# A change to a kernel

A Trainium2 kernel in raw Bass. Each change is traced through the code before it is run; then its result is given, and at the end why.

## The inputs

From the reference program:

~~~python
kernel_name = 'mk_adaln_ffn_d1_seqx_r8_26a2a9'
~~~

The reference program's inputs, by name, type and shape:

~~~text
x: float32 [32, 32, 256]
itok_B_0_7: int32 [32]
L0_cond_Wg: float32 [256, 1024]
L0_cond_Wu: float32 [256, 1024]
L0_cond_Wd: float32 [1024, 256]
L0_cond_Ag: float32 [8, 256, 16]
L0_cond_Bg: float32 [8, 16, 1024]
L0_cond_Au: float32 [8, 256, 16]
L0_cond_Bu: float32 [8, 16, 1024]
L0_cond_Ad: float32 [8, 1024, 16]
L0_cond_Bd: float32 [8, 16, 256]
L0_ffn_ln_w: float32 [256]
L0_ffn_ff_ln_w: float32 [256]
L0_ffn_wq: float32 [256, 2048]
L0_ffn_wk: float32 [256, 512]
L0_ffn_wv: float32 [256, 512]
L0_ffn_wo: float32 [2048, 256]
L0_ffn_wg: float32 [256, 16]
L0_ffn_w1: float32 [16, 256, 256]
L0_ffn_w3: float32 [16, 256, 256]
L0_ffn_w2: float32 [16, 256, 256]
~~~

## The kernel

This version passes the check below. Parts that the changes do not touch are left out, as marked.

~~~python
from contextlib import ExitStack
import numpy as np
import concourse.bass as bass
from concourse import mybir
ALU = mybir.AluOpType
ACT = mybir.ActivationFunctionType
F32 = mybir.dt.float32
F32R = mybir.dt.float32r
BF16 = mybir.dt.bfloat16
I32 = mybir.dt.int32
U32 = mybir.dt.uint32
AX = mybir.AxisListType
P = 128
SEQ = 32
D = 256
KD = D // P
T = 1024
NT = T // P
SPT = P // SEQ
GROUP = 512
NG = T // GROUP
TPG = GROUP // P
# ... lines 23 to 29 stand in the diff
QPK = HEADS // KVH
KVP = KVH // 2
HALF = KVH * SPT // 2
QKC = (HEADS + KVH) * HD // GROUP
NE, TOPK = 16, 4
EPS = 1e-5
SCALE = 1.0 / 8.0
WG, WU, BG, BU, WD, AD, MCOLS = 0, 256, 512, 640, 768, 1024, 1152
AG, AU, BD, HCOLS = 0, 256, 512, 768
QCHUNKS = (HEADS + 2 * KVH) * HD // GROUP
OCHUNKS = 4
OPARTS = KVP * QPK // 2
ECOLS = 3 * KD * D
ROW, WT, TOKEN = 276, 256, 272
CAP = T // P
SLOTS = NE * T
TRASH = T
ORDER = (0, 1, 2, 3, 4, 5, 13, 14, 15, 6, 7, 8, 9, 10, 11, 12)
NDYN = (T * TOPK + NE * (P - 1)) // P - NE
NBLK = NE + NDYN
HXR, XSR, YR, NACC = 4, 8, 6, 3
ROWS_DVE = NT - 2
TOP, INDEX, FLOATS, HIT, SEL, LESS, COUNT = 1, 2, 3, 4, 5, 6, 7
W13, W13_LO, WCOLS, W2COLS = 0, KD * 2 * D, KD * 4 * D, KD * D
R_THR, R_TRI, R_BLK, R_OFF = 0, 112, 368, 399
RCOLS = 430
C_COS, C_SIN, C_MASK, C_LN, C_FF, C_EXP, C_EPS, CCOLS = 0, 64, 128, 384, 386, 388, 389, 390
def build(nc, x, seq_adapter, cond_head, cond_w, qkv_w, wo_w, gate_w, expert_w, norms, consts, ff_row, route_tab, out):
    with ExitStack() as ctx:
        cursor = [nc.sbuf_base + 31 & ~31]
        def sb(name, shape, dt=F32):
            size = mybir.dt.size(dt) * int(np.prod(shape[1:]))
            t = nc.alloc_sbuf_tensor_at(name, shape, dt, offset=cursor[0])
            cursor[0] += size + 31 & ~31
            assert cursor[0] <= nc.sbuf_usable_end, (name, cursor[0], nc.sbuf_usable_end)
            return t
        def pair(name, shape):
            return sb(name + "_hi", shape, F32R), sb(name + "_lo", shape, F32R)
        def sem(name):
            return ctx.enter_context(nc.semaphore(name))
        def ps(name, shape):
            return ctx.enter_context(nc.psum_tensor(name, shape, F32))
        resid = sb("resid", [P, NT, D])
        ident = sb("ident", [P, P])
        cst = sb("cst", [P, CCOLS])
        staging_at = cursor[0]
        staging = sb("staging", [P, 2, MCOLS])
        seq_ids = sb("seq_ids", [P, NT * SPT], I32)
        part_id = sb("part_id", [P, 1], I32)
# ... lines 79 to 88 left out
        eidx = sb("eidx", [P, NE], I32)
# ... lines 90 to 107 left out
        fill = sb("fill", [P, ROW])
# ... lines 109 to 146 left out
        after = cursor[0]
# ... lines 148 to 155 left out
        ew_raw = [nc.alloc_sbuf_tensor_at(f"ew_raw{e}", [P, W13_LO], F32, offset=qkv_at + 4 * (e * WCOLS + W13_LO)) for e in range(NE)]
        acc_rows = [nc.alloc_sbuf_tensor_at(f"acc_rows{i}", [P, NT, D], F32, offset=qkv_at + 4 * i * NT * D) for i in range(NACC)]
        cursor[0] = qkv_at + 4 * NE * WCOLS
        msilu = sb("msilu", [P, D])
        mact = sb("mact", [P, 2, D])
        mactT = sb("mactT", [P, KD * P])
        cursor[0] = probs_end
        ew2 = sb("ew2", [P, NE, W2COLS])
        xs = nc.alloc_sbuf_tensor_at("xs", [P, XSR, ROW], F32, offset=staging_at)
        assert XSR * ROW <= 2 * MCOLS
        last_oT = [nc.alloc_sbuf_tensor_at(f"last_oT{i}", [P, QPK, P], F32R, offset=cursor[0] - 4 * W2COLS * (NE - 10) + 4 * QPK * P * i)
                   for i in range(2)]
        y = sb("y", [P, YR, D])
        xsT_hi, xsT_lo = pair("xsT", [P, 2, KD * P])
        parts_at = cursor[0]
        tab = sb("tab", [1, RCOLS])
        ends = sb("ends", [1, NE])
        full = sb("full", [1, NE, CAP - 1])
        more = sb("more", [1, NE])
        earlier = sb("earlier", [1, NE, NE])
        end_blk = sb("end_blk", [1, NE])
        step_row = sb("step_row", [1, NE])
        over = sb("over", [1, NDYN, NE])
        passed = sb("passed", [1, NDYN, NE])
        owner = sb("owner", [1, NDYN])
        row_sum = sb("row_sum", [1, NDYN])
        table_end = cursor[0]
        cursor[0] = parts_at
        w2_hi, w2_lo = pair("w2", [P, 2, W2COLS])
        assert cursor[0] >= table_end
        mactT_hi, mactT_lo = pair("mactT", [P, 2, KD * P])
        blk_rows = sb("blk_rows", [1, NDYN], I32)
        blk_exp = sb("blk_exp", [1, NDYN], I32)
        assert cursor[0] <= nc.sbuf_usable_end
        rows_dram = nc.dram_tensor("moe_rows", (SLOTS + P, ROW), F32, kind="Internal").ap()
        acc_dram = [nc.dram_tensor(f"moe_acc{i}", (T + P, D), F32, kind="Internal").ap() for i in range(NACC)]
        ringA = ps("ringA", [P, 2, GROUP])
        ringT = ps("ringT", [P, 2, GROUP])
        wide = ps("wide", [P, 4, GROUP])
        gu = [(ringA[:, 0, :], ringA[:, 1, :]), (ringT[:, 0, :], ringT[:, 1, :])]
        x_in = sem("x_in")
        cst_in = sem("cst_in")
        ids_in = sem("ids_in")
        ident_zero, ident_done = sem("ident_zero"), sem("ident_done")
        powers_set = sem("powers_set")
        mask_step, mask_done = sem("mask_step"), sem("mask_done")
# ... lines 202 to 207 stand in the diff
        xa_full, xa_masked = sem("xa_full"), sem("xa_masked")
        xa_hi_done, xa_lo_done = sem("xa_hi_done"), sem("xa_lo_done")
        da_masked, da_hi_done, da_lo_done = sem("da_masked"), sem("da_hi_done"), sem("da_lo_done")
        silu_done = sem("silu_done")
        act_done, act_zero = sem("act_done"), sem("act_zero")
        act_hi_done = sem("act_hi_done")
        act_lo_done = sem("act_lo_done")
        act_used = sem("act_used")
        c_full = sem("c_full")
        meansq1_done, shifted1_done, rstd1_done = sem("meansq1_done"), sem("shifted1_done"), sem("rstd1_done")
        h_ready = sem("h_ready")
        h2_ready, ff_done, last_rows, wg_scaled = sem("h2_ready"), sem("ff_done"), sem("last_rows"), sem("wg_scaled")
        kl_full = sem("kl_full")
        hT_hi_done, hT_lo_done = sem("hT_hi_done"), sem("hT_lo_done")
        h2T_hi_done, h2T_lo_done = sem("h2T_hi_done"), sem("h2T_lo_done")
        qk_full, qk_read, qk_roped = sem("qk_full"), sem("qk_read"), sem("qk_roped")
        kT_zero, blocks_zero, v_spread = sem("kT_zero"), sem("blocks_zero"), sem("v_spread")
        v_full, v_hi_done, v_lo_done = sem("v_full"), sem("v_hi_done"), sem("v_lo_done")
        qkT_full, qkT_hi_done, qkT_lo_done = sem("qkT_full"), sem("qkT_hi_done"), sem("qkT_lo_done")
        s_full, z_masked, zmax_done, z_shifted = sem("s_full"), sem("z_masked"), sem("zmax_done"), sem("z_shifted")
        prob_done, zsum_done, zinv_done = sem("prob_done"), sem("zsum_done"), sem("zinv_done")
        pT_full, pT_hi_done, pT_lo_done = sem("pT_full"), sem("pT_hi_done"), sem("pT_lo_done")
        o_full, o_normed = sem("o_full"), sem("o_normed")
        oT_full, oT_hi_done, oT_lo_done = sem("oT_full"), sem("oT_hi_done"), sem("oT_lo_done")
        y_full, x1_done = sem("y_full"), sem("x1_done")
        meansq2_done, shifted2_done, rstd2_done = sem("meansq2_done"), sem("shifted2_done"), sem("rstd2_done")
        eidx_done, eidx_f_done = sem("eidx_done"), sem("eidx_f_done")
        route_ready, fill_ready, fill_out, ffw_in, tab_in = (sem(n) for n in ("route_ready", "fill_ready", "fill_out", "ffw_in", "tab_in"))
        acc_set, id_set = sem("acc_set"), sem("id_set")
        FILLS, ACC_SETS = 9, NACC + 1
        logit_full, logit_read = sem("logit_full"), sem("logit_read")
        hit_step = sem("hit_step")
        exp_done = sem("exp_done")
        ginv_done = sem("ginv_done")
        rank_full, placed_done, gates_done = sem("rank_full"), sem("placed_done"), sem("gates_done")
        slot_done = sem("slot_done")
        hx_out = [sem(f"hx_out{i}") for i in range(HXR)]
        ends_full, ends_done = sem("ends_full"), sem("ends_done")
        tab_step, tab_done = sem("tab_step"), sem("tab_done")
        ew_in = [sem(f"ew_in{i}") for i in range(4 + (NE - 4) // 2)]
        ew_hi_done, ew_lo_done = sem("ew_hi_done"), sem("ew_lo_done")
        xs_in = [sem(f"xs_in{i}") for i in range(XSR)]
        xsT_full, xsT_hi_done, xsT_lo_done = sem("xsT_full"), sem("xsT_hi_done"), sem("xsT_lo_done")
        m_full, m_silu, m_act = sem("m_full"), sem("m_silu"), sem("m_act")
        mT_full, mT_done = sem("mT_full"), sem("mT_done")
        mT_hi_done, w2_hi_done, w2_lo_done = sem("mT_hi_done"), sem("w2_hi_done"), sem("w2_lo_done")
        d_full, y_done = sem("d_full"), sem("y_done")
        y_out = [sem(f"y_out{i}") for i in range(NACC)]
        acc_in = [sem(f"acc_in{i}") for i in range(NACC * NT // 2)]
        acc_summed = sem("acc_summed")
        out_rows, out_done = sem("out_rows"), sem("out_done")
        x_dram = x.rearrange("b s d -> (b s) d").rearrange("(t p) d -> p t d", p=P)
        out_dram = out.rearrange("b s d -> (b s) d").rearrange("(t p) d -> p t d", p=P)
        chunks = [(cond_head, head_hi[:, :], head_lo[:, :])]
        chunks += [(cond_w[:, m, :], cw_hi[:, m, :], cw_lo[:, m, :]) for m in range(MH)]
        FIRST_QKV = len(chunks)
        chunks += [(qkv_w[:, c, :], qkvw_hi[:, c, :, :].rearrange("p k n -> p (k n)"),
                    qkvw_lo[:, c, :, :].rearrange("p k n -> p (k n)")) for c in range(QCHUNKS)]
        FIRST_WO = len(chunks)
        per = KVP * QPK // OCHUNKS
        chunks += [(wo_w[:, c * per:(c + 1) * per, :].rearrange("p k n -> p (k n)"),
                    wo_hi[:, c * per:(c + 1) * per, :].rearrange("p k n -> p (k n)"),
                    wo_lo[:, c * per:(c + 1) * per, :].rearrange("p k n -> p (k n)"))
                   for c in range(OCHUNKS)]
        chunks += [(gate_w, wg_hi[:, :, :].rearrange("p k n -> p (k n)"),
                    wg_lo[:, :, :].rearrange("p k n -> p (k n)"))]
        assert len(chunks) == NCH
        def wait(eng, semaphore, value):
# ... lines 276 to 281 stand in the diff
            return gu[0][k] if g == 0 else wide[:, 3, :]
        def xa_bank(g, i):
            return gu[1][i] if g == 0 else wide[:, 3, :]
        def attn_bank(t):
            return wide[:, 3, D:2 * D] if isinstance(t, int) and t == 0 else ringT[:, 1, D:2 * D]
        def kl_bank(moe):
            return wide[:, 3 - (moe - (NT - 2)), :] if isinstance(moe, int) and moe >= NT - 2 else ringT[:, 1, :]
        logit_bank, rank_bank = ringA[:, 1, 0:NE], ringA[:, 1, D:D + NE]
        ends_bank = wide[:, 0, 0:NE]
        last_y = wide[:, 0, 0:D]
        gu_bank = [ringT[:, i, :] for i in range(2)]
        down_bank = [wide[:, i, 0:D] for i in range(2)]
        xs_bank = [wide[:, 2 + i, 0:KD * P] for i in range(2)]
        act_bank = [ringA[:, i, 0:KD * P] for i in range(2)]
        def turned(c, part, qT):
            if c > 0:
                return [(qT[:, c - 1, :, :].rearrange("p s (g q) -> p g s q", g=QPK),
                         ringT[:, c % 2, :].rearrange("p (g s q) -> p g s q", g=QPK, s=SPT))]
            bank = ringT[:, 0, :].rearrange("p (a s k) -> p a s k", a=KVP, s=SPT)
            rows = [slice(j * HD, (j + 1) * HD) for j in range(2)]
            return [(kT_blk[row, :, :, part, j, :], bank[row, :, :, :]) for j, row in enumerate(rows)]
        def oT_heads(t, a, part):
            if isinstance(t, int) and t == NT - 1 and a == KVP - 1:
                return last_oT[part][:, :, :]
            return (oT_hi, oT_lo)[part][:, a * QPK:(a + 1) * QPK, :]
        def o_turned(t, a, part):
            return (oT_heads(t, a, part).rearrange("p g (s q) -> p g s q", s=SPT),
                    ringT[:, a % 2, :].rearrange("p (s g q) -> p g s q", s=SPT, g=QPK))
        def lo_part(lo, full, hi):
            return dict(out=lo, in0=full, in1=hi.bitcast(F32), op=ALU.subtract)
        block = ctx.enter_context(nc.Block())
        @block.sync
        def _(sp):
            def raw(n, src, cols):
                wait(sp, lo_done, n - 1)
                sp.dma_start(staging[:, n % 2, 0:cols], src).then_inc(raw_in[n % 2], 16)
            sp.dma_start(x_rows[:, :, :], x_dram[:, 0:TPG, :]).then_inc(x_in, 16)
            raw(0, chunks[0][0], chunks[0][1].shape[-1])
            raw(1, chunks[1][0], chunks[1][1].shape[-1])
            sp.dma_start(seq_ids[:, :], seq_adapter.partition_broadcast(P)).then_inc(ids_in, 16)
            sp.dma_start(cst[:, 0:C_LN], consts).then_inc(cst_in, 16)
            sp.dma_start(cst[:, C_LN:C_EXP], norms).then_inc(cst_in, 16)
            for n in range(2, FIRST_WO + 2):
                raw(n, chunks[n][0], chunks[n][1].shape[-1])
                if n == 3:
                    sp.wait_ge(xT_full, KD)
                    sp.dma_start(x_rows[:, :, :], x_dram[:, TPG:NT, :]).then_inc(x_in, 16)
            sp.wait_ge(fill_ready, 2)
            for i in range(FILLS):
                rows = slice(16 * i * P, min(16 * (i + 1) * P, SLOTS + P))
                n = (rows.stop - rows.start) // P
                sp.dma_start(rows_dram[rows, :].rearrange("(n p) c -> p n c", p=P),
                             fill[:, :].unsqueeze(1).broadcast_to([P, n, ROW])).then_inc(fill_out, 16)
            sp.dma_start(acc_dram[0][T:T + P, :], fill[:, 0:D]).then_inc(acc_set, 16)
            sp.dma_start(acc_dram[0][0:T, :], x.rearrange("b s d -> (b s) d")).then_inc(acc_set, 16)
            for i in range(1, len(acc_dram)):
                sp.dma_start(acc_dram[i].rearrange("(n p) d -> p n d", p=P),
                             fill[:, 0:D].unsqueeze(1).broadcast_to([P, NT + 1, D])).then_inc(acc_set, 16)
# ... lines 340 to 348 left out
            for n in range(FIRST_WO + 2, FIRST_WO + OCHUNKS):
                raw(n, chunks[n][0], chunks[n][1].shape[-1])
            spread_v(1)
            raw(NCH - 1, chunks[NCH - 1][0], chunks[NCH - 1][1].shape[-1])
# ... lines 353 to 360 left out
                sp.dma_start(ew2[:, e, :], expert_w[e, :, W13_LO:]).then_inc(ew_in[load_sem(i)], 16)
            sp.wait_ge(v_full, NT)
            sp.wait_ge(qkT_full, QKC * NT)
            for i in range(6):
                expert_in(i)
            sp.wait_ge(o_full, NT)
            for i in range(6, 8):
                expert_in(i)
            sp.wait_ge(oT_full, KVP * NT)
            expert_in(8)
            sp.wait_ge(y_full, NT)
            sp.dma_start(tab[:, :], route_tab).then_inc(tab_in, 16)
            for i in range(9, 13):
                expert_in(i)
            def rows_in(b):
                if b >= XSR:
                    old = b - XSR
                    sp.wait_ge(y_out[old % NACC], 16 * (old // NACC + 1))
                if b < NE:
                    src = rows_dram[ORDER[b] * T:ORDER[b] * T + P, :]
                else:
                    row = sp.value_load(blk_rows[0:1, b - NE:b - NE + 1], min_val=0, max_val=SLOTS)
                    src = rows_dram[bass.ds(row, P), :]
                sp.dma_start(xs[:, b % XSR, :], src).then_inc(xs_in[b % XSR], 16)
            for i in range(HXR):
                sp.wait_ge(hx_out[i], 16 * TOPK * NT // HXR)
            for b in range(NBLK):
                if b == NE:
                    sp.wait_ge(tab_done, 2)
                rows_in(b)
                if b == XSR - 1:
                    sp.wait_ge(ends_full, 1)
                    for i in range(13, NE):
                        expert_in(i)
            sp.wait_ge(m_full, NBLK)
            acc_tiles = [a.rearrange("(t p) d -> p t d", p=P) for a in acc_dram]
            for i, b in enumerate(range(NBLK - NACC, NBLK)):
                a = b % NACC
                sp.wait_ge(y_out[a], 16 * (b // NACC + 1))
                for h in range(NT // 2):
                    tiles = slice(2 * h, 2 * h + 2)
                    sp.dma_start(acc_rows[a][:, tiles, :], acc_tiles[a][:, tiles, :]).then_inc(acc_in[i * NT // 2 + h], 16)
            for h in range(NT // 2):
                sp.wait_ge(out_rows, h + 1)
                sp.dma_start(out_dram[:, 2 * h:2 * h + 2, :], acc_rows[a][:, 2 * h:2 * h + 2, :]).then_inc(out_done, 16)
            sp.wait_ge(out_done, 16 * (NT // 2))
        @block.gpsimd
# ... lines 408 to 429 stand in the diff
                split(n)
                if n == 2:
                    pool.wait_ge(fill_ready, 1)
                    pool.iota(fill[:, TOKEN:ROW].bitcast(I32), pattern=[[0, ROW - TOKEN]], base=TRASH, channel_multiplier=1
                              ).then_inc(fill_ready, 1)
                if n + 2 < FIRST_WO:
                    load_hi(n + 2)
            def row_scales(g):
                cols = slice(g * TPG, (g + 1) * TPG)
                pool.wait_ge(meansq1_done, TPG * (g + 1))
                pool.tensor_scalar(shifted1[:, cols], meansq1[:, cols], EPS, None, ALU.add).then_inc(shifted1_done, 1)
                pool.wait_ge(shifted1_done, g + 1)
                pool.tensor_tensor(rstd1[:, cols], shifted1[:, cols],
                                   cst[:, C_EXP:C_EXP + 1].broadcast_to([P, TPG]), ALU.pow).then_inc(rstd1_done, 1)
            pool.wait_ge(powers_set, 2)
            row_scales(0)
            pool.wait_ge(rstd1_done, 1)
            def attention_rows(t):
                wait(pool, kl_full, t)
                pool.tensor_tensor(hrow[:, 0, :], resid[:, t, :], rstd1[:, bass.ds(t, 1)].broadcast_to([P, D]),
                                   ALU.mult).then_inc(h_ready, 1)
            def rope_add(t, c):
                pool.wait_ge(qk_read, QKC * t + c + 1)
                wait(pool, qkT_full, QKC * t)
                cos = qc[:, c % 2, :].rearrange("p (h f d) -> p h f d", f=2, d=HD // 2)
                sin = qs[:, c % 2, :].rearrange("p (h f d) -> p h f d", f=2, d=HD // 2)
                rot = qr[:, c, :].rearrange("p (h f d) -> p h f d", f=2, d=HD // 2)
                for f in range(2):
                    last = pool.tensor_tensor(rot[:, :, f, :], cos[:, :, f, :], sin[:, :, 1 - f, :], ALU.add)
                last.then_inc(qk_roped, 1)
            def shift(t, half):
                pool.wait_ge(zmax_done, 2 * t + half + 1)
                zv = z[:, half * 2:half * 2 + 2, :, :].rearrange("p a n k -> p (a n) k")
                pool.tensor_tensor(zv, zv, zmax[:, half * HALF:(half + 1) * HALF].unsqueeze(2).broadcast_to([P, HALF, SEQ]),
                                   ALU.subtract).then_inc(z_shifted, 1)
            def moe_rows(t):
                if t == 0:
                    pool.wait_ge(ffw_in, 16)
                if t >= HXR:
                    pool.wait_ge(hx_out[t % HXR], 16 * TOPK * (t // HXR))
                pool.iota(hx[:, t % HXR, TOKEN:ROW].bitcast(I32), pattern=[[0, ROW - TOKEN]], base=t * P, channel_multiplier=1
                          ).then_inc(id_set, 1)
                pool.wait_ge(x1_done, t + 1)
                if t < ROWS_DVE:
                    pool.tensor_tensor(hx[:, t % HXR, 0:D], resid[:, t, :], ffw[:, :], ALU.mult).then_inc(ff_done, 1)
                pool.wait_ge(meansq2_done, t + 1)
                pool.tensor_tensor(shifted2[:, t:t + 1], meansq2[:, t:t + 1], cst[:, C_EPS:C_EPS + 1], ALU.add).then_inc(shifted2_done, 1)
                pool.wait_ge(shifted2_done, t + 1)
                pool.tensor_tensor(rstd2[:, t:t + 1], shifted2[:, t:t + 1], cst[:, C_EXP:C_EXP + 1], ALU.pow).then_inc(rstd2_done, 1)
                if t < ROWS_DVE:
                    pool.wait_ge(rstd2_done, t + 1)
                    pool.wait_ge(ff_done, t + 1)
                    pool.tensor_tensor(hx[:, t % HXR, 0:D], hx[:, t % HXR, 0:D], rstd2[:, t:t + 1].broadcast_to([P, D]),
                                       ALU.mult).then_inc(h2_ready, 1)
            def scatter(m, k):
# ... lines 485 to 514 left out
            pool.affine_select(out=below_diag[:, :], in_=below_diag[:, :], compare_op=ALU.is_gt, fill=0.0,
                               base=0, pattern=[[1, P]], channel_multiplier=-1).then_inc(route_ready, 1)
            pool.tensor_scalar(before_[:, 0, :], eidx[:, :], float(T // P), None, ALU.mult).then_inc(route_ready, 1)
            def attend(t, moe=True, rows=True, attn=True, wo=False):
# ... lines 519 to 522 left out
                if wo:
                    for c in range(OCHUNKS):
                        load_hi(FIRST_WO + c)
                for half in range(2):
                    shift(t, half)
                if attn:
                    for c in range(QKC):
                        rope_add(t + 1, c)
                        if wo and c in (0, 2):
                            split(FIRST_WO + c // 2)
# ... lines 533 to 538 left out
            for n in range(FIRST_WO + 2, NCH - 1):
# ... lines 540 to 542 left out
            pool.wait_ge(raw_in[n % 2], 16 * (n // 2 + 1))
            pool.tensor_tensor(wg_f[:, :, :], staging[:, n % 2, 0:KD * NE].rearrange("p (k n) -> p k n", k=KD),
                               cst[:, C_FF:C_FF + KD].unsqueeze(2).broadcast_to([P, KD, NE]), ALU.mult).then_inc(wg_scaled, 1)
# ... lines 546 to 580 left out
        def _(act_e):
            def copy(out, in_, scale=None):
                if scale is None:
                    return act_e.activation(out, in_, ACT.Copy)
                return act_e.activation(out, in_, ACT.Copy, scale=scale)
            def x_hi(g, k):
                act_e.wait_ge(xT_full, KD * g + k + 1)
                copy(xT[g][0][:, k, :], xT_bank(g, k)).then_inc(xT_hi_done, 1)
            def xa_hi(g, i):
                act_e.wait_ge(xa_masked, 2 * g + i + 1)
                copy(xa_parts[g][0][:, i, :], xa[:, i, :]).then_inc(xa_hi_done, 1)
            def down_a_hi(g):
                act_e.wait_ge(da_masked, g + 1)
                copy(da_hi[:, :], xa[:, 1, :]).then_inc(da_hi_done, 1)
            def hidden(s):
# ... lines 596 to 600 left out
                copy(act_hi[:, s % 2, :], act[:, s % 2, :]).then_inc(act_hi_done, 1)
            def rows_out(g):
                act_e.wait_ge(c_full, g + 1)
                for i in range(TPG):
                    rows = wide[:, i // 2, (i % 2) * D:(i % 2 + 1) * D]
                    copy(resid[:, g * TPG + i, :], rows)
# ... lines 607 to 609 left out
            def kl_hi(moe, attn):
                if moe is not None:
                    wait(act_e, logit_full, moe)
                    copy(h2T_hi[:, :, :].rearrange("p k n -> p (k n)"), kl_bank(moe)[:, 0:KD * P]).then_inc(h2T_hi_done, 1)
                if attn is not None:
                    for k in range(KD):
                        last = copy(hT_hi[:, k, :], attn_bank(attn)[:, k * P:(k + 1) * P],
                                    cst[:, C_LN + k:C_LN + k + 1])
                    last.then_inc(hT_hi_done, 1)
            def v_part(t):
                act_e.wait_ge(v_full, t + 1)
                wait(act_e, v_spread, 16 * SPT * t)
                copy(v[:, 0, :], ringA[:, 1, :]).then_inc(v_hi_done, 1)
            def residual_square(t):
                act_e.wait_ge(x1_done, t + 1)
                act_e.wait_ge(meansq1_done, NT) if isinstance(t, int) and t == 0 else wait(act_e, meansq2_done, t)
                act_e.activation(squares[:, :], resid[:, t, :], ACT.Square, scale=D ** -0.5,
                                 accum_out=meansq2[:, t:t + 1]).then_inc(meansq2_done, 1)
            def turned_hi(t, chunks_):
                for c in chunks_:
                    act_e.wait_ge(qkT_full, QKC * t + c + 1)
                    for dst, src in turned(c, 0, qT_hi):
                        last = copy(dst, src)
                    last.then_inc(qkT_hi_done, 1)
            def outputs_hi(t, a):
                act_e.wait_ge(oT_full, KVP * t + a + 1)
                copy(*o_turned(t, a, 0)).then_inc(oT_hi_done, 1)
            def exponentials(t):
                for half in range(2):
                    act_e.wait_ge(z_shifted, 2 * t + half + 1)
                    zv = z[:, half * 2:half * 2 + 2, :, :].rearrange("p a n k -> p (a n k)")
                    act_e.activation(zv, zv, ACT.Exp).then_inc(prob_done, 1)
            def probs_hi(t, j):
                act_e.wait_ge(pT_full, 2 * t + j + 1)
                copy(pT_hi[:, j * 4:(j + 1) * 4, :].rearrange("p a n -> p (a n)"), ringT[:, j, :]).then_inc(pT_hi_done, 1)
            def gates_exp(m):
                act_e.wait_ge(hit_step, COUNT * m + LESS)
                act_e.wait_ge(rstd2_done, m + 1)
                if m == 0:
                    act_e.wait_ge(fill_out, 16 * FILLS)
                    act_e.wait_ge(acc_set, 16 * ACC_SETS)
                act_e.activation(ex[:, m, NE:NE + TOPK], ex[:, m, NE:NE + TOPK], ACT.Exp, scale=rstd2[:, m:m + 1],
                                 accum_out=gsum[:, m:m + 1]).then_inc(exp_done, 1)
                act_e.activation(ex[:, m, 0:NE], ex[:, m, 0:NE], ACT.Exp, scale=rstd2[:, m:m + 1]).then_inc(exp_done, 1)
            def attend(t, before=True, moe=True, rows=True):
                if moe:
                    residual_square(t - 2)
                if before:
                    for a in range(1, KVP):
                        outputs_hi(t - 1, a)
                exponentials(t)
                for j in range(2):
                    probs_hi(t, j)
                if t >= 3:
                    gates_exp(t - 3)
                first_turned = 1 if before else 2
                turned_hi(t + 1, range(first_turned))
                v_part(t + 1)
                turned_hi(t + 1, range(first_turned, QKC))
                if rows or moe:
# ... lines 670 to 679 stand in the diff
                    x_hi(1, s - X_STEP)
                elif XA_STEP <= s < XA_STEP + 2:
                    xa_hi(1, s - XA_STEP)
                elif s % MH == 0 and s > 0:
                    down_a_hi(s // MH - 1)
                elif s == MH + 1:
                    rows_out(0)
                elif s == ROWS_STEP:
                    act_e.wait_ge(cst_in, 32)
                    act_e.wait_ge(kl_full, 1)
                    kl_hi(None, 0)
            down_a_hi(1)
            rows_out(1)
            act_e.wait_ge(meansq1_done, NT)
            act_e.wait_ge(kT_zero, 1)
            v_part(0)
            turned_hi(0, range(QKC))
            act_e.wait_ge(kl_full, 2)
            kl_hi(None, 1)
            attend(0, before=False, moe=False)
            attend(1, moe=False)
            attend(2)
            for t in range(3, NT - 2):
                attend(t)
            attend(NT - 2, rows=False)
            def expert_hi(i):
                e = ORDER[i]
                act_e.wait_ge(ew_in[load_sem(i)], 32 if i < 4 else 64)
                copy(ew[:, e, W13:W13_LO], ew_raw[e][:, :]).then_inc(ew_hi_done, 1)
            t = NT - 1
            residual_square(t - 2)
            outputs_hi(t - 1, 1)
            expert_hi(0)
            for a in range(2, KVP):
                outputs_hi(t - 1, a)
            exponentials(t)
            for j in range(2):
                probs_hi(t, j)
            gates_exp(t - 3)
            expert_hi(1)
            act_e.wait_ge(kl_full, NT + 2)
            kl_hi(t - 2, None)
            gates_exp(t - 2)
            outputs_hi(t, 0)
            outputs_hi(t, 1)
            act_e.wait_ge(kl_full, NT + 3)
            kl_hi(t - 1, None)
            outputs_hi(t, 2)
            outputs_hi(t, 3)
# ... lines 729 to 736 left out
            copy(hx[:, t % HXR, 0:D], hx[:, t % HXR, 0:D], rstd2[:, t:t + 1]).then_inc(last_rows, 1)
# ... lines 738 to 740 left out
            copy(ends[:, :], ends_bank[0:1, :]).then_inc(ends_done, 1)
            def rows_hi(b):
                act_e.wait_ge(xsT_full, b + 1)
                wait(act_e, m_full, b - 1)
                copy(xsT_hi[:, b % 2, :], xs_bank[b % 2]).then_inc(xsT_hi_done, 1)
            def silu(b):
                act_e.wait_ge(m_full, b + 1)
                wait(act_e, m_act, b)
                act_e.activation(msilu[:, :], gu_bank[b % 2][:, 0:D], ACT.Silu).then_inc(m_silu, 1)
            def expert_of(b):
                return ORDER[b] if b < NE else act_e.value_load(blk_exp[0:1, b - NE:b - NE + 1], min_val=0, max_val=NE - 1)
            def act_turned_hi(b):
                act_e.wait_ge(mT_full, b + 1)
                wait(act_e, d_full, b - 1)
                copy(mactT_hi[:, b % 2, :], act_bank[b % 2]).then_inc(mT_hi_done, 1)
            def weights_hi(b, e):
                wait(act_e, d_full, b - 1)
                copy(w2_hi[:, b % 2, :], ew2[:, bass.ds(e, 1), :].rearrange("p o n -> p (o n)")).then_inc(w2_hi_done, 1)
            def scaled(b, e):
                act_e.wait_ge(d_full, b + 1)
                if b >= YR:
                    act_e.wait_ge(y_out[(b - YR) % NACC], 16 * ((b - YR) // NACC + 1))
                if b < NE:
                    g = xs[:, b % XSR, WT + e:WT + e + 1]
                else:
                    g = xs[:, b % XSR, bass.ds(e + WT, 1)]
                copy(y[:, b % YR, :], down_bank[b % 2], g).then_inc(y_done, 1)
            rows_hi(0)
            of_block = {b: ORDER[b] for b in range(NE)}
            for b in range(NBLK + 3):
                if b + 1 < NBLK:
                    rows_hi(b + 1)
                if NE + 2 <= b < NBLK + 2:
                    act_turned_hi(b - 2)
                if b >= 3:
                    scaled(b - 3, of_block[b - 3])
                if NE + 1 <= b < NBLK + 1:
                    weights_hi(b - 1, of_block[b - 1])
                if b == NE:
                    act_e.wait_ge(tab_done, 2)
                if NE <= b < NBLK:
                    of_block[b] = expert_of(b)
                if b + 3 < NE:
                    expert_hi(b + 3)
                if b < NBLK:
                    silu(b)
        @block.vector
        def _(dve):
# ... lines 789 to 795 stand in the diff
                dve.tensor_tensor(**lo_part(xT[g][1][:, k, :], xT_bank(g, k), xT[g][0][:, k, :])).then_inc(xT_lo_done, 1)
            dve.memset(act[:, 0, :], 0.0).then_inc(act_zero, 1)
            x_low(0, 0)
            first_split(0)
            x_low(0, 1)
            dve.wait_ge(ids_in, 16)
            dve.wait_ge(mask_step, 1)
            dve.tensor_copy(part_f[:, :], part_id[:, :]).then_inc(mask_done, 1)
            dve.wait_ge(mask_done, 1)
            dve.tensor_scalar(row_off[:, :], seq_ids[:, :], -float(RANK), part_f[:, 0:1], ALU.mult, ALU.add).then_inc(mask_done, 1)
            dve.wait_ge(mask_done, 2)
            dve.tensor_scalar(below[:, :], row_off[:, :], RANK - 0.5, None, ALU.is_le).then_inc(mask_done, 1)
            dve.wait_ge(mask_done, 3)
            dve.scalar_tensor_tensor(out=amask[:, :], in0=row_off[:, :], scalar=0.0, in1=below[:, :],
                                     op0=ALU.is_ge, op1=ALU.mult).then_inc(mask_done, 1)
            dve.wait_ge(mask_done, 4)
            dve.wait_ge(eidx_done, 1)
            dve.tensor_copy(eidx_f[:, :], eidx[:, :]).then_inc(eidx_f_done, 1)
            first_split(1)
            def masked(dst, g, src):
                picked = amask[:, g * TPG * SPT:(g + 1) * TPG * SPT].unsqueeze(2).broadcast_to([P, TPG * SPT, SEQ])
                return dve.tensor_tensor(dst.rearrange("p (s n) -> p s n", n=SEQ), src.rearrange("p (s n) -> p s n", n=SEQ),
                                         picked, ALU.mult)
            def xa_mask(g, i):
                dve.wait_ge(xa_full, 2 * g + i + 1)
                masked(xa[:, i, :], g, xa_bank(g, i)).then_inc(xa_masked, 1)
            def xa_low(g, i):
                dve.wait_ge(xa_hi_done, 2 * g + i + 1)
                dve.tensor_tensor(**lo_part(xa_parts[g][1][:, i, :], xa[:, i, :], xa_parts[g][0][:, i, :])).then_inc(xa_lo_done, 1)
            def down_a(g):
                dve.wait_ge(act_used, MH * (g + 1))
                wait(dve, meansq1_done, TPG * g)
                masked(xa[:, 1, :], g, wide[:, 2, :]).then_inc(da_masked, 1)
                dve.wait_ge(da_hi_done, g + 1)
                dve.tensor_tensor(**lo_part(da_lo[:, :], xa[:, 1, :], da_hi[:, :])).then_inc(da_lo_done, 1)
            def hidden(s):
                dve.wait_ge(silu_done, s + 1)
                dve.tensor_tensor(act[:, s % 2, :], silu_g[:, s % 2, :], gu[s % 2][1], ALU.mult).then_inc(act_done, 1)
                dve.wait_ge(act_hi_done, s + 1)
                dve.tensor_tensor(**lo_part(act_lo[:, s % 2, :], act[:, s % 2, :], act_hi[:, s % 2, :])).then_inc(act_lo_done, 1)
            def kl_lo(moe, attn):
                if moe is not None:
                    dve.tensor_tensor(**lo_part(h2T_lo[:, :, :].rearrange("p k n -> p (k n)"), kl_bank(moe)[:, 0:KD * P],
                                                h2T_hi[:, :, :].rearrange("p k n -> p (k n)"))).then_inc(h2T_lo_done, 1)
                if attn is not None:
                    for k in range(KD):
                        last = dve.scalar_tensor_tensor(
                            out=hT_lo[:, k, :], in0=attn_bank(attn)[:, k * P:(k + 1) * P],
                            scalar=cst[:, C_LN + k:C_LN + k + 1], in1=hT_hi[:, k, :].bitcast(F32),
                            op0=ALU.mult, op1=ALU.subtract)
                    last.then_inc(hT_lo_done, 1)
            def rope_products(t, c):
# ... lines 848 to 851 left out
                for dst, col in ((qc, C_COS), (qs, C_SIN)):
                    table = cst[:, col:col + HD].unsqueeze(1).broadcast_to([P, heads, HD])
# ... lines 854 to 862 left out
            def turned_low(t, c):
                dve.wait_ge(qkT_hi_done, QKC * t + c + 1)
                for (hi, src), (lo, _src) in zip(turned(c, 0, qT_hi), turned(c, 1, qT_lo)):
                    last = dve.tensor_tensor(**lo_part(lo, src, hi))
# ... lines 867 to 913 left out
            def mask_scores(t, half):
                dve.wait_ge(s_full, 2 * t + half + 1)
                pairs = slice(half * 2, half * 2 + 2)
                mask = cst[:, C_MASK:C_MASK + 2 * P].unsqueeze(1).broadcast_to([P, 2, 2 * P])
# ... lines 918 to 1173 left out
        def _(pe):
# ... lines 1175 to 1179 left out
            def turn_x(g, k):
# ... lines 1181 to 1183 left out
                for i in range(TPG):
                    mm = pe.transpose(xT_bank(g, k)[:, i * P:(i + 1) * P], x_rows[:, i, k * P:(k + 1) * P], ident[:, :])
# ... lines 1186 to 1232 left out
            def rows_turned(moe, attn):
                if moe is not None:
                    pe.wait_ge(x1_done, moe + 1)
                    for k in range(KD):
                        mm = pe.transpose(kl_bank(moe)[:, k * P:(k + 1) * P], resid[:, moe, k * P:(k + 1) * P], ident[:, :])
                if attn is not None:
                    pe.wait_ge(h_ready, attn + 1)
                    for k in range(KD):
                        mm = pe.transpose(attn_bank(attn)[:, k * P:(k + 1) * P], hrow[:, 0, k * P:(k + 1) * P], ident[:, :])
# ... lines 1242 to 1260 left out
            def turn_qk(t, c):
# ... lines 1262 to 1268 left out
                for n in range(GROUP // P):
                    mm = pe.transpose(ringT[:, c % 2, n * P:(n + 1) * P], qr[:, c, n * P:(n + 1) * P], ident[:, :])
# ... lines 1271 to 1283 left out
            def turn_p(t, j, before):
# ... lines 1285 to 1291 left out
                for a in range(KVP):
                    n = j * 4 + a
                    rows = z[:, n // 2, (n % 2) * SPT:(n % 2 + 1) * SPT, :].rearrange("p s k -> p (s k)")
                    mm = pe.transpose(ringT[:, j, a * P:(a + 1) * P], rows, ident[:, :])
# ... lines 1296 to 1306 left out
            def turn_o(t, a):
# ... lines 1308 to 1319 left out
                for s in range(SPT):
                    mm = pe.transpose(ringT[:, a % 2, s * P:(s + 1) * P], o_rows[:, s, a, :], ident[:, :])
                mm.then_inc(oT_full, 1)
            def attention_out(t, part, attn=True):
# ... lines 1324 to 1328 left out
                elif part == 0:
                    pe.wait_ge(oT_lo_done, KVP * (t + 1))
                    if isinstance(t, int) and t == 0:
                        pe.wait_ge(lo_done, FIRST_WO + OCHUNKS)
# ... lines 1333 to 1342 left out
            def unread_products(n, bank):
                for _ in range(n):
                    pe.matmul(bank, ident[:, :], resid[:, 0:2, :].rearrange("p t d -> p (t d)"), start=True, stop=True,
# ... lines 1346 to 1348 left out
            pe.wait_ge(ident_done, 1)
# ... lines 1350 to 1512 left out
            def rows_in_turned(b):
                pe.wait_ge(xs_in[b % XSR], 16 * (b // XSR + 1))
                wait(pe, xsT_lo_done, b - 1)
                for k in range(KD):
                    mm = pe.transpose(xs_bank[b % 2][:, k * P:(k + 1) * P], xs[:, b % XSR, k * P:(k + 1) * P], ident[:, :])
# ... lines 1518 to 1528 left out
            def act_turn(b):
                pe.wait_ge(m_act, b + 1)
                wait(pe, mT_done, b - 1)
                for k in range(KD):
                    mm = pe.transpose(act_bank[b % 2][:, k * P:(k + 1) * P], mact[:, b % 2, k * P:(k + 1) * P], ident[:, :])
# ... lines 1534 to 1578 left out
def lay_out(inputs):
    def ktiles(w):
        return w.reshape(-1, P, w.shape[-1]).transpose(1, 0, 2)
    i = {k: np.asarray(v) for k, v in inputs.items()}
    def adapters(w):
        return w.transpose(1, 0, 2).reshape(w.shape[1], NAD * RANK)
# ... lines 1585 to 1613 left out
def kernel(**inputs):
# ... lines 1615 to 1618 left out
    args = [nc.dram_tensor(f"in_{n}", laid[n].shape, mybir.dt.from_np(laid[n].dtype), kind="ExternalInput").ap() for n in _INPUTS]
    out = nc.dram_tensor("out_0", inputs["x"].shape, F32, kind="ExternalOutput").ap()
# ... lines 1621 to 1623 left out
~~~

## The check

Each version is built for the chip and then run in the instruction-level simulator with its race detector on. The run must end, and the outputs must be finite and agree with the reference within bounds. A version can fail by a data race, a semaphore race, a deadlock, NaN or inf, wrong values, a read of memory that it has not written, or a refusal by the build. The simulator fills memory that was never written with NaN and refuses most reads of bytes that still belong to an earlier tile.

## Change 1, to the kernel above

~~~diff
--- before.py
+++ after.py
@@ -23,7 +23,8 @@
 X_STEP, XA_STEP, ROWS_STEP = 2, 4, 12
 HID = 1024
 MH = HID // P
-HI_RING = 5
+HI_RING = 4
+EARLY = 3
 NAD = 8
 RANK = 16
 HEADS, KVH, HD = 32, 8, 64
@@ -202,6 +203,7 @@
         raw_in = [sem(f"raw_in{i}") for i in range(2)]
         NCH = 1 + MH + QCHUNKS + OCHUNKS + 1
         hi_in = [sem(f"hi_in{i}") for i in range(HI_RING)]
+        early_hi = sem("early_hi")
         lo_done = sem("lo_done")
         pair_full = sem("pair_full")
         xT_full, xT_hi_done, xT_lo_done = sem("xT_full"), sem("xT_hi_done"), sem("xT_lo_done")
@@ -276,6 +278,11 @@
             if isinstance(value, int) and value <= 0:
                 return
             eng.wait_ge(semaphore, value)
+        def hi_wait(eng, n):
+            if 1 <= n <= EARLY:
+                eng.wait_ge(early_hi, n)
+            else:
+                eng.wait_ge(hi_in[n % HI_RING], 16 * (n // HI_RING + (n % HI_RING == 0)))
         def load_sem(i):
             return i if i < 4 else 4 + (i - 4) // 2
         def xT_bank(g, k):
@@ -408,22 +415,20 @@
         def _(pool):
             def load_hi(n):
                 pool.dma_start(chunks[n][1], chunks[n][0]).then_inc(hi_in[n % HI_RING], 16)
-            for n in range(4):
-                load_hi(n)
-                if n == 0:
-                    pool.memset(ident[:, :], 0.0).then_inc(ident_zero, 1)
-                    pool.iota(eidx[:, :], pattern=[[1, NE]], base=0, channel_multiplier=0).then_inc(eidx_done, 1)
-                    pool.iota(part_id[:, :], pattern=[[0, 1]], base=0, channel_multiplier=1).then_inc(mask_step, 1)
-                    pool.memset(cst[:, C_EXP:C_EXP + 1], -0.5).then_inc(powers_set, 1)
-                    pool.memset(fill[:, :], 0.0).then_inc(fill_ready, 1)
-                    pool.memset(cst[:, C_EPS:C_EPS + 1], EPS).then_inc(powers_set, 1)
-                    pool.wait_ge(ident_zero, 1)
-                    pool.affine_select(out=ident[:, :], in_=ident[:, :], compare_op=ALU.not_equal, fill=1.0,
-                                       base=0, pattern=[[-1, P]], channel_multiplier=1).then_inc(ident_done, 1)
+            load_hi(0)
+            pool.memset(ident[:, :], 0.0).then_inc(ident_zero, 1)
+            pool.iota(eidx[:, :], pattern=[[1, NE]], base=0, channel_multiplier=0).then_inc(eidx_done, 1)
+            pool.iota(part_id[:, :], pattern=[[0, 1]], base=0, channel_multiplier=1).then_inc(mask_step, 1)
+            pool.memset(cst[:, C_EXP:C_EXP + 1], -0.5).then_inc(powers_set, 1)
+            pool.memset(fill[:, :], 0.0).then_inc(fill_ready, 1)
+            pool.memset(cst[:, C_EPS:C_EPS + 1], EPS).then_inc(powers_set, 1)
+            pool.wait_ge(ident_zero, 1)
+            pool.affine_select(out=ident[:, :], in_=ident[:, :], compare_op=ALU.not_equal, fill=1.0,
+                               base=0, pattern=[[-1, P]], channel_multiplier=1).then_inc(ident_done, 1)
             def split(n):
                 _src, hi, lo = chunks[n]
                 pool.wait_ge(raw_in[n % 2], 16 * (n // 2 + 1))
-                pool.wait_ge(hi_in[n % HI_RING], 16 * (n // HI_RING + 1))
+                hi_wait(pool, n)
                 pool.wait_ge(lo_done, n)
                 pool.tensor_tensor(**lo_part(lo, staging[:, n % 2, 0:hi.shape[-1]], hi)).then_inc(lo_done, 1)
             for n in range(2, FIRST_WO):
@@ -670,10 +675,17 @@
                     act_e.wait_ge(kl_full, t + 3)
                     kl_hi(t - 2 if moe else None, t + 2 if rows else None)
                 outputs_hi(t, 0)
+            def first_hi(n):
+                _src, hi, _lo = chunks[n]
+                act_e.wait_ge(raw_in[n % 2], 16 * (n // 2 + 1))
+                copy(hi, staging[:, n % 2, 0:hi.shape[-1]]).then_inc(early_hi, 1)
             for k in range(KD):
                 x_hi(0, k)
+            first_hi(1)
+            first_hi(2)
             for i in range(2):
                 xa_hi(0, i)
+            first_hi(3)
             for s in range(MH * NG):
                 hidden(s)
                 if X_STEP <= s < X_STEP + KD:
@@ -789,7 +801,7 @@
             def first_split(n):
                 _src, hi, lo = chunks[n]
                 dve.wait_ge(raw_in[n], 16)
-                dve.wait_ge(hi_in[n], 16)
+                hi_wait(dve, n)
                 dve.tensor_tensor(**lo_part(lo, staging[:, n, 0:hi.shape[-1]], hi)).then_inc(lo_done, 1)
             def x_low(g, k):
                 dve.wait_ge(xT_hi_done, KD * g + k + 1)
~~~

### Trace

1. Hunks in order.
 - Constants: `HI_RING` goes from 5 to 4; `EARLY = 3` is new.
 - Semaphores: `early_hi` is added; the `hi_in` list shrinks by one.
 - Helper `hi_wait(eng, n)`: chunks 1 to 3 wait on `early_hi`, the others on `hi_in[n % 4]`.
 - Pool: `load_hi(0)` alone replaces `load_hi(0..3)`; the setup operations are unindented; `split` uses `hi_wait`.
 - Scalar engine: `first_hi(n)` copies `staging[:, n % 2, ...]` to the chunk's hi buffer. Calls for 1 and 2 follow `x_hi(0, k)`; the call for 3 follows `xa_hi(0, i)`.
 - Vector engine: `first_split` uses `hi_wait`.

2. Chunk numbering. `MH` = 1024/128 = 8, so chunk 0 is the head and chunks 1 to 8 are `cw` rows 0 to 7. `QCHUNKS` = (32 + 16)*64/512 = 6, so `FIRST_WO` = 15. The wo chunks are 15 to 18, `NCH` = 20, and chunk 19 is the gate weight. Chunks 1, 2 and 3 are therefore `cw_hi[:, 0..2, :]`, each 1152 columns wide.

3. Are all hi buffers still written? Chunk 0 comes from `load_hi(0)` and 1 to 3 from `first_hi`. The Pool loop runs n = 2 to 14 with `load_hi(n + 2)` under `n + 2 < FIRST_WO`, giving 4 to 14. `load_hi(FIRST_WO + c)` gives 15 to 18. Chunk 19 takes the printed `wg_f` path, whose hi lines are left out and untouched. No chunk through 18 is missing or written twice.

4. Wait values with ring 4, formula `16 * (n // HI_RING + (n % HI_RING == 0))`.
 - `hi_in[0]` receives chunks 0, 4, 8, 12, 16. n=0 gives 16, n=4 gives 32, n=8 gives 48, n=16 gives 80. These are the cumulative counts.
 - `hi_in[1]` receives 5, 9, 13, 17, as chunk 1 no longer increments it. n=5 gives 16, n=9 gives 32, n=17 gives 64.
 - `hi_in[2]` receives 6, 10, 14, 18: n=6 gives 16, n=18 gives 64.
 - `hi_in[3]` receives 7, 11, 15: n=7 gives 16, n=15 gives 48.
 All counts match, so the suspicion of an off-by-one after dropping three loads closes on the added term for residue 0.

5. Can two DMAs on one ring semaphore be in flight together? The Trainium skill's DMA page warns that two DMAs sharing a semaphore can fill each other's count.
 - `load_hi(4)` is issued after `split(2)`, which waits `lo_done` ≥ 2. That follows `first_split(0)`, which waited for `hi_in[0]` ≥ 16. Chunk 0 has landed by then.
 - In the middle, `load_hi(9)` follows `split(7)`, and chunk 5 on the same semaphore was consumed by `split(5)`.
 - For wo, 15 to 18 use residues 3, 0, 1, 2, all distinct. Their predecessors 11 to 14 were consumed by the splits of the first loop, which precede `attend` on Pool.
 One DMA per semaphore is outstanding at any time.

6. `early_hi` counts. Only the scalar engine increments it, in program order for chunks 1, 2, 3. Chunk n waits for n. Values 1, 2 and 3 thus each name their own copy, and the scalar queue is strict FIFO by the skill. No foreign increment can meet these waits.

7. `raw_in` seen from the new reader. `first_hi(1)` waits `raw_in[1]` ≥ 16; `first_hi(2)` waits `raw_in[0]` ≥ 32; `first_hi(3)` waits `raw_in[1]` ≥ 32. The sync engine's `raw(n)` sends chunks 0, 2, 4 to `raw_in[0]` and 1, 3, 5 to `raw_in[1]`. Could a later load help satisfy an earlier wait? `raw(3)` waits `lo_done` ≥ 2, i.e. `first_split(1)`, which waits `early_hi` ≥ 1 and hence follows the scalar wait for chunk 1. `raw(4)` waits `lo_done` ≥ 3, i.e. `split(2)`, which waits `early_hi` ≥ 2. `raw(5)` waits `lo_done` ≥ 4, behind `early_hi` ≥ 3. Each is ordered.

8. Is `staging` overwritten while the scalar engine still reads it? Slot 1 holding chunk 1 is replaced by `raw(3)`; the chain is scalar copy completes, `early_hi` = 1, `first_split(1)`, `lo_done` = 2, `raw(3)`. Slot 0 holding chunk 2 is replaced by `raw(4)` after `early_hi` = 2 and `lo_done` = 3. Slot 1 holding chunk 3 is replaced by `raw(5)` after `early_hi` = 3 and `lo_done` = 4. The split and the hi copy both only read staging. Every overwrite is ordered.

9. Who may read hi early? The split's `in1=hi.bitcast(F32)` is behind `early_hi`. The tensor engine's waits on these chunks are in left-out lines, unaltered by the diff; a wait on `lo_done` covers the hi copy through the chain of step 8. What those lines hold is not settled here. Nothing printed reads `cw_hi` under another condition.

10. Deadlock, scalar engine first. `x_hi(0, 0)` and `x_hi(0, 1)` need `xT_full`, from x, `ident_done` and the tensor engine. The Pool setup for `ident` still runs first: `load_hi(0)`, memset, `wait_ge(ident_zero, 1)`, select. Then `first_hi(1)` needs `raw(1)`, issued with no effective wait (value 0 is skipped).
 `first_hi(2)` needs `raw(2)`, which needs `lo_done` ≥ 1. On the vector engine that is `x_low(0, 0)`, needing only `x_hi(0, 0)`, then `first_split(0)`, needing `raw_in[0]` and `hi_in[0]`. Neither needs anything behind `first_hi(2)`.
 Then `xa_hi(0, i)` needs `xa_masked`. The vector engine reaches `first_split(1)` with `early_hi` = 1 already on its way, after mask steps that depend only on Pool's setup and the ids DMA. No cycle shows.

11. Does `first_hi(3)` close a cycle, as it sits behind `xa_hi(0, 1)` and in front of every `hidden(s)`? It needs `raw(3)`, i.e. `lo_done` ≥ 2, met by `first_split(1)` on the vector engine, printed before the mask helpers. On the sync engine, `raw(3)` follows only `raw(2)`; the wait for `xT_full` comes after it. Pool's `split(3)` waits for `early_hi` 3, while `split(2)` and `load_hi(4)` do not. The remaining link is `xa_full`, produced in left-out tensor lines. It would cycle only if the xa product needed chunk 3 split; that product takes the head, chunk 0, as its weight by name, and the lines themselves cannot be checked. `hidden(0)` uses `cw` row 0, chunk 1, with nothing upstream in reverse.

12. Pool's other waits. The unindented operations kept their order, with `fill_ready`, `powers_set`, `eidx_done` and `mask_step` incremented as before. The removed loads 1 to 3 had increments that only the replaced `split` and `first_split` waits are seen to use.

13. Legality and values. `copy` is an `activation` with Copy from SBUF F32 to an F32R buffer, the same form as `copy(act_hi...)`; source and destination are both [128, 1152], and staging is `MCOLS` wide. Rounding may differ from the DMA cast, but lo is computed from the hi actually stored, so hi + lo still recovers the weight. SBUF does not grow; the semaphore total is unchanged at minus one plus one.

14. Forecast. No fault is found. The riskiest new access is the scalar read of `staging[:, 1, :]` for chunk 3 against `raw(5)`; `hi_wait(pool, n)` before `lo_done`, with `wait(sp, lo_done, n - 1)`, closes it. The residual doubt is the left-out tensor waits. The version should pass.

Verdict before the run: it passes the check (chance of passing: 90 in 100).

### Result

The version passed the check.

## Why change 1 passed

A near version failed with a semaphore race:

~~~text
SemaphoreRace: DVE (I-3371) waits for semaphore $110 hi_in0 >= 16, which can be met by Pool (I-851) (incremented it to 16) and also by Pool (I-863) (incremented it to 32): on hardware the wait may pass after either.
~~~

From that version to this one (the hunks that bear on the fault; 4 others are left out):

~~~diff
--- before.py
+++ after.py
@@ -24,6 +24,6 @@
 HID = 1024
 MH = HID // P
-HI_RING = 5
-ACT_HI = range(1, 4)
+HI_RING = 4
+EARLY = 3
 NAD = 8
 RANK = 16
@@ -410,20 +416,18 @@
             def load_hi(n):
                 pool.dma_start(chunks[n][1], chunks[n][0]).then_inc(hi_in[n % HI_RING], 16)
-            for n in (0, *range(ACT_HI.stop, 6)):
-                load_hi(n)
-                if n == 0:
-                    pool.memset(ident[:, :], 0.0).then_inc(ident_zero, 1)
-                    pool.iota(eidx[:, :], pattern=[[1, NE]], base=0, channel_multiplier=0).then_inc(eidx_done, 1)
-                    pool.iota(part_id[:, :], pattern=[[0, 1]], base=0, channel_multiplier=1).then_inc(mask_step, 1)
-                    pool.memset(cst[:, C_EXP:C_EXP + 1], -0.5).then_inc(powers_set, 1)
-                    pool.memset(fill[:, :], 0.0).then_inc(fill_ready, 1)
-                    pool.memset(cst[:, C_EPS:C_EPS + 1], EPS).then_inc(powers_set, 1)
-                    pool.wait_ge(ident_zero, 1)
-                    pool.affine_select(out=ident[:, :], in_=ident[:, :], compare_op=ALU.not_equal, fill=1.0,
-                                       base=0, pattern=[[-1, P]], channel_multiplier=1).then_inc(ident_done, 1)
+            load_hi(0)
+            pool.memset(ident[:, :], 0.0).then_inc(ident_zero, 1)
+            pool.iota(eidx[:, :], pattern=[[1, NE]], base=0, channel_multiplier=0).then_inc(eidx_done, 1)
+            pool.iota(part_id[:, :], pattern=[[0, 1]], base=0, channel_multiplier=1).then_inc(mask_step, 1)
+            pool.memset(cst[:, C_EXP:C_EXP + 1], -0.5).then_inc(powers_set, 1)
+            pool.memset(fill[:, :], 0.0).then_inc(fill_ready, 1)
+            pool.memset(cst[:, C_EPS:C_EPS + 1], EPS).then_inc(powers_set, 1)
+            pool.wait_ge(ident_zero, 1)
+            pool.affine_select(out=ident[:, :], in_=ident[:, :], compare_op=ALU.not_equal, fill=1.0,
+                               base=0, pattern=[[-1, P]], channel_multiplier=1).then_inc(ident_done, 1)
             def split(n):
                 _src, hi, lo = chunks[n]
                 pool.wait_ge(raw_in[n % 2], 16 * (n // 2 + 1))
-                pool.wait_ge(hi_in[n % HI_RING], 16 * (n // HI_RING + 1))
+                hi_wait(pool, n)
                 pool.wait_ge(lo_done, n)
                 pool.tensor_tensor(**lo_part(lo, staging[:, n % 2, 0:hi.shape[-1]], hi)).then_inc(lo_done, 1)
@@ -434,5 +438,5 @@
                     pool.iota(fill[:, TOKEN:ROW].bitcast(I32), pattern=[[0, ROW - TOKEN]], base=TRASH, channel_multiplier=1
                               ).then_inc(fill_ready, 1)
-                if 6 <= n + 2 < FIRST_WO:
+                if n + 2 < FIRST_WO:
                     load_hi(n + 2)
             def row_scales(g):
~~~

The easiest place to break is the vector engine's wait in `first_split(0)`. `hi_wait(dve, 0)` asks `hi_in[0]` for 16, and with `HI_RING = 4` chunk 4 later raises the same semaphore. `load_hi(4)` is issued only under `if n + 2 < FIRST_WO:`, after `split(2)`. On Pool that split first executes `pool.wait_ge(lo_done, n)` with n = 2, so both first splits, and hence the wait on chunk 0, are over.

The near version used a ring of 5 and `for n in (0, *range(ACT_HI.stop, 6)):`, which issues chunks 0, 4 and 5 with no wait on chunk 0's consumer. Chunks 0 and 5 share `hi_in[0]`. That fits the message: hi_in0 >= 16 can be met at 16 or at 32, both from Pool. The two Pool instructions are likely `load_hi(0)` and `load_hi(5)`, and the waiter likely `first_split(0)`.

The deciding rule is in the message: a wait must not be reachable by an increment that is ordered neither after the wait nor after the increments it counts. The DMA page of the Trainium skill gives the hardware reason: increments from two DMAs in flight on one semaphore can fill each other's count.

Chunks 1 to 3 count on `early_hi`, which only the scalar engine raises.

The trace in hindsight. Step 5 decided it: `load_hi(4)` is issued after `split(2)`, whose `lo_done` wait follows `first_split(0)`. That is the ordering the near version lacked. The recounted targets agree: 32 for chunk 4, 48 for 15, 80 for 16, and 64 for 17 and 18.



Step 5's "One DMA per semaphore is outstanding at any time" and step 12 do not cover chunk 19, whose hi handling is left out. Steps 9 and 11 rested on left-out tensor lines, step 11 partly on the head's name. The pass settles, for the simulator, the doubts about early reads of hi, the xa cycle and the counts.

To carry over. When DMA loads sharing a ring of semaphores are regrouped or issued earlier, check for each semaphore on which a wait counts one load and not the next that the next load on it is issued only after the previous one is known to have completed, or after every wait on the previous one has been passed, including waits on another engine.
